# A change to a kernel

A Trainium2 kernel in Tile for eight cores. Each change is traced through the code before it is run; then its result is given, and at the end why.

## The inputs

From the reference program:

~~~python
kernel_name = 'mk_conv_seq_d2_conv_nchw96_r2_13c71b'
~~~

The reference program's inputs, by name, type and shape, before any split over the cores:

~~~text
x: bfloat16 [16, 48, 32, 32]
L0_conv_fc1_w: bfloat16 [48, 48]
L0_conv_fc1_b: bfloat16 [48]
L0_conv_fc1_s: bfloat16 [48]
L0_conv_fc1_t: bfloat16 [48]
L0_conv_ew: bfloat16 [96, 96]
L0_conv_eb: bfloat16 [96]
L0_conv_es: bfloat16 [96]
L0_conv_et: bfloat16 [96]
L0_conv_fc2_w: bfloat16 [48, 96]
L0_conv_fc2_b: bfloat16 [48]
L0_conv_fc2_s: bfloat16 [48]
L0_conv_fc2_t: bfloat16 [48]
L1_conv_w_f: bfloat16 [192, 96, 3, 3]
L1_conv_b_f: bfloat16 [192]
L1_conv_w_b: bfloat16 [192, 96, 3, 3]
L1_conv_b_b: bfloat16 [192]
L1_conv_w_proj: bfloat16 [48, 96]
L1_conv_gamma: bfloat16 [48]
L1_conv_beta: bfloat16 [48]
~~~

## The kernel

This version passes the check below.

~~~python
from contextlib import ExitStack
import numpy as np
from concourse import mybir
import concourse.bass as bass
F32 = mybir.dt.float32
BF = mybir.dt.bfloat16
U32 = mybir.dt.uint32
U16 = mybir.dt.uint16
AF = mybir.ActivationFunctionType
OP = mybir.AluOpType
AX = mybir.AxisListType
def input_shard_spec():
    return {"x": (("core_a", "core_b", "hbm"), None, None, None)}
def _consts():
    p = np.arange(128)
    eye = np.eye(128, dtype=np.float32)
    off = {}
    cols = []
    n = 0
    def put(name, a):
        nonlocal n
        off[name] = (n, n + a.shape[1])
        cols.append(a.astype(np.float32))
        n += a.shape[1]
    put("I", eye)
    put("IH", 0.5 * eye)
    put("IQ", 0.25 * eye)
    i2 = (p[:, None] % 64 == np.arange(64)[None]).astype(np.float32)
    put("I2", i2)
    put("BO", np.where(eye > 0, -4096.0, -0.5 * (p[:, None] // 64 == p[None] // 64)))
    put("MK", np.repeat((p[:, None] % 8 == np.arange(8)[None]).astype(np.float32), 64, axis=1))
    sel = np.zeros((128, 8, 128), np.float32)
    for q in range(128):
        sel[q, (q % 64) // 8, (q // 64) * 64:(q // 64) * 64 + 64] = 1
    nA = n
    put("SEL", sel.reshape(128, 1024))
    r = np.zeros((128, 2, 128), np.float32)
    r[np.arange(48), 0, np.arange(48)] = 1
    r[np.arange(48), 1, 64 + np.arange(48)] = 1
    put("R", r.reshape(128, 256))
    cb = np.concatenate(cols, 1)
    import ml_dtypes
    cb = cb.astype(ml_dtypes.bfloat16)
    cmb = ((p[:, None] % 64 == p[None] % 64) & (p[:, None] % 64 < 48)) / 16.0
    cf = np.concatenate([eye, (p % 64)[:, None], cmb], 1).astype(np.float32)
    return cb, off, cf, nA
def kernel(tc, ins, outs):
    nc = tc.nc
    out = outs[0][:, :, :, :]
    pe, act, dve, pool, sp = nc.tensor, nc.scalar, nc.vector, nc.gpsimd, nc.sync
    ET = mybir.EngineType
    cbn, off, cfn, nA = _consts()
    cbd = nc.inline_tensor(cbn, "kcb")
    cfd = nc.inline_tensor(cfn, "kcf")
    idd = [nc.dram_tensor("idx_scratch%d" % i, (2, 4096), BF) for i in range(2)]
    ins = {k: v[tuple(slice(None) for _ in v.shape)] for k, v in ins.items()}
    x = ins["x"]
    with tc.tile_pool(name="c", bufs=1) as cp, tc.tile_pool(name="w", bufs=2) as wp, \
            tc.tile_pool(name="za", bufs=2, space=bass.MemoryType.PSUM) as zap, \
            tc.tile_pool(name="zb", bufs=2, space=bass.MemoryType.PSUM) as zbp, \
            tc.tile_pool(name="pw", bufs=1, space=bass.MemoryType.PSUM) as pw_pool, \
            tc.tile_pool(name="ps", bufs=3, space=bass.MemoryType.PSUM) as pp, \
            tc.manual_schedule(engines={ET.PE, ET.Activation, ET.DVE, ET.Pool, ET.SP}):
        def ps(name):
            return pp.tile([128, 512], F32, name=name, tag="w")
        def psa(name):
            return zap.tile([128, 512], F32, name=name, tag="za")
        def psb(name):
            return zbp.tile([128, 512], F32, name=name, tag="zb")
        act.preload_act_table_set("sqrt_and_others")
        dm = cp.tile([128, 512], BF, name="dm")
        dve.memset(dm[:], 0.0)
        x2 = cp.tile([96, 2, 32, 32], BF, name="x2")
        xs = x.rearrange("b c h w -> c b (h w)")
        act.dma_start(out=x2[0:48].rearrange("c b h w -> c b (h w)"), in_=xs)
        act.dma_start(out=x2[48:96].rearrange("c b h w -> c b (h w)"), in_=xs)
        cb = cp.tile([128, cbn.shape[1]], BF, name="cb")
        fw = cp.tile([48, 48], BF, name="fw")
        cf = cp.tile([128, cfn.shape[1]], F32, name="cf")
        prm = {}
        def pcol(name, key, rows, n, q=sp):
            t_ = cp.tile([128, 1], BF, name="prm_" + name)
            prm[name] = t_
            if len(rows) == 2:
                dve.memset(t_[:], 0.0)
            for r0 in rows:
                q.dma_start(out=t_[r0:r0 + n], in_=ins[key].unsqueeze(1))
        x1 = cp.tile([128, 32, 2, 34], BF, name="x1")
        hs = cp.tile([128, 32, 2, 34], BF, name="hs")
        WX = cp.tile([128, 3, 4, 128], BF, name="WX")
        WH = cp.tile([128, 3, 4, 128], BF, name="WH")
        BA = cp.tile([128, 2, 8, 2, 96], BF, name="BA")
        WcT = cp.tile([98, 2, 96], BF, name="WcT")
        xw = cp.tile([98, 2, 8, 2, 64], BF, name="xw")
        F = cp.tile([96, 2, 128], BF, name="F")
        PJ = cp.tile([128, 2, 128], BF, name="PJ")
        xn = cp.tile([128, 2, 8, 48], F32, name="xn")
        ysb = cp.tile([128, 4, 2, 4, 32], BF, name="ysb")
        xg = cp.tile([128, 4, 2, 4, 32], BF, name="xg")
        ally = cp.tile([128, 8, 4, 256], BF, name="ally")
        allx = cp.tile([128, 8, 1024], BF, name="allx")
        alls = cp.tile([128, 8, 2], F32, name="alls")
        wpj = cp.tile([48, 128], BF, name="wpj")
        snd = cp.tile([128, 2], F32, name="snd")
        mh = cp.tile([128, 1], F32, name="mh")
        sp.dma_start(out=fw[:], in_=ins["L0_conv_fc1_w"])
        pcol("fs", "L0_conv_fc1_s", (0,), 48)
        pcol("fb", "L0_conv_fc1_b", (0,), 48, pool)
        pcol("ft", "L0_conv_fc1_t", (0,), 48, pool)
        sp.dma_start(out=cb[:, 0:576], in_=cbd[:, 0:576])
        ewt = cp.tile([96, 96], BF, name="ewt")
        sp.dma_start(out=ewt[:], in_=ins["L0_conv_ew"])
        pcol("es", "L0_conv_es", (0,), 96)
        pcol("eb", "L0_conv_eb", (0,), 96)
        pcol("et", "L0_conv_et", (0,), 96)
        wraw = cp.tile([128, 4 * 864], BF, name="wraw")
        for d, k in enumerate(("L1_conv_w_f", "L1_conv_w_b")):
            src = ins[k].rearrange("(g o) i a b -> o g (i a b)", g=4)
            dst = wraw[:].rearrange("p (g f) -> p g f", g=4)
            sp.dma_start(out=dst[64 * d:64 * d + 48], in_=src)
        sp.dma_start(out=cf[:], in_=cfd[:])
        sp.dma_start(out=cb[:, 576:nA], in_=cbd[:, 576:nA])
        sp.dma_start(out=cb[:, nA:], in_=cbd[:, nA:])
        f2w = cp.tile([48, 96], BF, name="f2w")
        sp.dma_start(out=f2w[:], in_=ins["L0_conv_fc2_w"])
        pcol("s2", "L0_conv_fc2_s", (0, 64), 48)
        pcol("b2", "L0_conv_fc2_b", (0, 64), 48)
        pcol("t2", "L0_conv_fc2_t", (0, 64), 48)
        dve.memset(wpj[:], 0.0)
        sp.dma_start(out=wpj[:].rearrange("o (d c) -> o d c", d=2)[:, :, 0:48],
                     in_=ins["L1_conv_w_proj"].rearrange("o (d c) -> o d c", d=2))
        pcol("ga", "L1_conv_gamma", (0, 64), 48)
        pcol("be", "L1_conv_beta", (0, 64), 48)
        def C(name, rows=slice(None)):
            a, b = off[name]
            return cb[rows, a:b]
        def P(name, n=128):
            return prm[name][0:n]
        I = C("I")
        IF = cf[:, 0:128]
        jcol = cf[:, 128:129]
        CMB = cf[:, 129:257]
        warm = pw_pool.tile([128, 512], F32, name="warm")
        def dummy(k=1, n=208):
            for _ in range(k):
                pe.matmul(warm[:, 0:n], lhsT=dm[:, 0:128], rhs=dm[:, 0:n], start=True, stop=True)
        whl = cp.tile([96, 3, 98], BF, name="whl")
        Ts = [None] * 33
        Ts[0] = wp.tile([112, 4, 64], F32, name="T", bufs=3)
        dve.memset(whl[:, 1, 96:98], 0.0)
        dve.memset(Ts[0][:, 3], 0.0)
        AS = [cp.tile([112, 64], F32, name="AS%d" % c) for c in range(2)]
        for c in range(2):
            dve.memset(AS[c][:], 0.0)
        dve.memset(snd[:], 0.0)
        dve.memset(mh[:], 1e-5)
        pool.memset(xw[96:98].rearrange("p a b c d -> p (a b c d)").bitcast(U32), 0x3F803F80)
        pool.memset(F[:].rearrange("p a b -> p (a b)").bitcast(U32), 0)
        pool.memset(PJ[:].rearrange("p a b -> p (a b)").bitcast(U32), 0)
        pool.memset(WX[:].rearrange("p a b c -> p (a b c)").bitcast(U32), 0)
        pool.memset(WH[:].rearrange("p a b c -> p (a b c)").bitcast(U32), 0)
        def pads(t_):
            v_ = t_[:].rearrange("p s b w -> p (s b) w")
            pool.memset(v_[0:128, :, 0:34:33], 0.0)
        dummy(k=22)
        x2v = x2[:].rearrange("c b (wr r) (wc k) -> c b wr r wc k", wr=4, wc=4)
        WR = [(0, 3), (1, 2)]
        def xwcopy(hf, w, fn):
            for b in range(2):
                o_ = xw[0:96, hf, 4 * b:4 * b + 4, w, :].rearrange("p q (r k) -> p r q k", r=8)
                fn(o_, x2v[:, b, WR[hf][w]])
        xwcopy(0, 0, dve.tensor_copy)
        xwcopy(0, 1, act.copy)
        xwcopy(1, 0, pool.tensor_copy)
        xwcopy(1, 1, pool.tensor_copy)
        pls = {}
        def lstm_mm(i, al):
            xh, kw = divmod(i, 3)
            pl = al("pl")
            for g in range(4):
                o0 = g * 864 + xh * 432
                sc = ("IH" if g != 2 else "I") if xh == 0 else ("IQ" if g != 2 else "IH")
                for d in range(2):
                    r = slice(64 * d, 64 * d + 48)
                    src = wraw[r, o0:o0 + 432].rearrange("p (i k) -> p i k", k=9)[:, :, 3 + kw]
                    pe.matmul(pl[r, g * 48:g * 48 + 48], lhsT=src, rhs=C(sc)[r, 64 * d:64 * d + 48], start=True, stop=True)
            pls[i] = pl
        def lstm_ev(i, ds=(0, 1), cp_=None):
            cp_ = cp_ or act.copy
            xh, kw = divmod(i, 3)
            Wd = (WX, WH)[xh]
            plv = pls[i][:, 0:192].rearrange("p (g o) -> p g o", g=4)
            if 0 in ds:
                cp_(Wd[0:48, kw, :, 0:48], plv[0:48])
            if 1 in ds:
                cp_(Wd[64:112, kw, :, 64:112], plv[64:112])
        weffb = cp.tile([48, 49], F32, name="weffb")
        dve.tensor_scalar(weffb[:, 0:48], fw[:], P("fs", 48), None, OP.mult)
        dve.tensor_scalar(weffb[:, 48:49], P("fb", 48), P("fs", 48), P("ft", 48), OP.mult, OP.add)
        whm = cp.tile([48, 98], BF, name="whm")
        dve.tensor_copy(whm[:, 0:48], weffb[:, 0:48])
        dve.tensor_copy(whm[:, 96:97], weffb[:, 48:49])
        dve.tensor_tensor(whm[:, 48:96], weffb[:, 0:48], whm[:, 0:48], OP.subtract)
        dve.tensor_tensor(whm[:, 97:98], weffb[:, 48:49], whm[:, 96:97], OP.subtract)
        pw = ps("pw")
        pe.matmul(pw[0:98, 0:48], lhsT=whm[:], rhs=I[0:48, 0:48], start=True, stop=True)
        W1T = cp.tile([98, 48], BF, name="W1T")
        act.copy(W1T[:], pw[0:98, 0:48])
        for d, k in enumerate(("L1_conv_b_f", "L1_conv_b_b")):
            bsrc = ins[k].rearrange("(u g o) -> u g o", u=1, g=4)
            sp.dma_start(out=WX[48:49, 1, :, 64 * d:64 * d + 48], in_=bsrc)
            sp.dma_start(out=WX[49:50, 1, 2, 64 * d:64 * d + 48], in_=bsrc[:, 2])
        def pair_ap(hf, p, k=98):
            return xw[0:k, hf, p].rearrange("p w n -> p (w n)")
        ss = cp.tile([128, 2, 8], F32, name="ss")
        mx = cp.tile([128, 2, 8], F32, name="mx")
        rn = cp.tile([128, 2, 8], F32, name="rn")
        sqv = cp.tile([128, 2, 8], F32, name="sqv")
        nods, sqs, Dqs, xnTs, Gs = [], [], [], [], [[], []]
        for hf in range(2):
            nd = ps("nd")
            ndv = nd[:, 0:384].rearrange("p (q c) -> p q c", q=8)
            for p in range(8):
                pe.matmul(ndv[:, p], lhsT=pair_ap(hf, p), rhs=W1T[:], start=(p == 0), stop=True, skip_group_check=True)
            nods.append(ndv)
        for hf in range(2):
            sq = wp.tile([128, 384], F32, name="sq")
            act.activation(sq[:], nods[hf], AF.Square)
            sqs.append(sq)
        def norms(hf):
            dve.tensor_reduce(ss[:, hf], sqs[hf][:].rearrange("p (q c) -> p q c", q=8), AX.X, OP.add)
            dve.tensor_scalar(mx[:, hf], ss[:, hf], 1e-24, None, OP.max)
            dve.tensor_scalar(sqv[:, hf], ss[:, hf], 1e24, 1.0, OP.mult, OP.min)
            act.activation(mx[:, hf], mx[:, hf], AF.Sqrt)
            dve.tensor_scalar(sqv[:, hf], sqv[:, hf], 1.0 / 64, None, OP.add)
            Dq = wp.tile([128, 8, 64], BF, name="Dq")
            pool.tensor_tensor(Dq[:], C("I2").unsqueeze(1).to_broadcast([128, 8, 64]),
                               sqv[:, hf].unsqueeze(2).to_broadcast([128, 8, 64]), OP.mult)
            Dqs.append(Dq)
        def normalize(hf):
            dve.reciprocal(rn[:, hf], mx[:, hf])
            for j in range(2):
                q = slice(4 * j, 4 * j + 4)
                dve.tensor_tensor(xn[:, hf, q], nods[hf][:, q], rn[:, hf, q].unsqueeze(2).to_broadcast([128, 4, 48]), OP.mult)
        def transp(hf, js=(0, 1)):
            if len(xnTs) <= hf:
                xnTs.append([[wp.tile([128, 4, 64], F32, name="xnT%d%d" % (j, w)) for w in range(2)] for j in range(2)])
            xnT = xnTs[hf]
            for j in js:
                pts = [(psa, psb)[j]("pt") for w in range(2)]
                for p in range(4):
                    for w in range(2):
                        r = slice(64 * w, 64 * w + 64)
                        ptv = pts[w][:, 0:256].rearrange("p (q n) -> p q n", q=4)
                        pe.matmul(ptv[64 * w:64 * w + 48, p], lhsT=xn[r, hf, 4 * j + p, :], rhs=IF[r, r], start=True, stop=True)
                for w in range(2):
                    r = slice(64 * w, 64 * w + 48)
                    (act.copy if w == 0 or hf == 1 else dve.tensor_copy)(
                        xnT[j][w][r], pts[w][r, 0:256].rearrange("p (q n) -> p q n", q=4))
        def gram_dq(hf, j):
            G = (psb if hf == 1 else ps)("G")
            Gv = G[:, 0:256].rearrange("p (q m) -> p q m", q=4)
            pe.matmul(Gv, lhsT=C("BO"), rhs=Dqs[hf][:, 4 * j:4 * j + 4], start=True, stop=False, skip_group_check=True)
            Gs[hf].append(Gv)
        def gram(hf, j):
            for p in range(4):
                for w in range(2):
                    a = xnTs[hf][j][w][64 * w:64 * w + 48, p]
                    pe.matmul(Gs[hf][j][64 * w:64 * w + 64, p], lhsT=a, rhs=a, start=False, stop=True, skip_group_check=True)
        esb = cp.tile([96, 1], F32, name="esb")
        pe1 = psa("pe1")
        eT = cp.tile([48, 3, 96], F32, name="eT")
        wc = cp.tile([96, 3, 49], F32, name="wc")
        bA = cp.tile([96, 1], F32, name="bA")
        for j in range(2):
            pe.matmul(pe1[0:48, j * 96:j * 96 + 96], lhsT=ewt[:, 48 * j:48 * j + 48], rhs=I[0:96, 0:96], start=True, stop=True)
        esf = cp.tile([96, 1], F32, name="esf")
        pool.tensor_copy(esf[:], P("es", 96))
        pool.tensor_scalar(esb[:], P("eb", 96), P("es", 96), P("et", 96), OP.mult, OP.add)
        act.copy(eT[:, 2], pe1[0:48, 0:96])
        act.copy(eT[:, 1], pe1[0:48, 96:192])
        norms(0)
        dve.tensor_tensor(eT[:, 0], eT[:, 2], eT[:, 1], OP.subtract)
        dummy(k=13)
        lstm_mm(0, psb)
        lstm_ev(0)
        normalize(0)
        pe2 = ps("pe2")
        for j in range(3):
            pe.matmul(pe2[0:96, 49 * j:49 * j + 49], lhsT=eT[:, j], rhs=weffb[:], start=True, stop=True)
        act.activation(wc[:].rearrange("p a b -> p (a b)"), pe2[0:96, 0:147], AF.Identity, scale=esf[:])
        norms(1)
        transp(0, (0,))
        transp(0, (1,))
        normalize(1)
        gram_dq(0, 0)
        gram_dq(0, 1)
        dummy(k=3)
        gram(0, 0)
        gram(0, 1)
        act.preload_act_table_set("gelu_and_others")
        pool.tensor_copy(whl[:, :, 0:48], wc[:, :, 0:48])
        pool.tensor_tensor(whl[:, :, 48:96], wc[:, :, 0:48], whl[:, :, 0:48], OP.subtract)
        pool.tensor_tensor(bA[:], wc[:, 2, 48:49], esb[:], OP.add)
        for j in (0,):
            pool.tensor_copy(whl[:, j, 96:97], bA[:])
            pool.tensor_tensor(whl[:, j, 97:98], bA[:], whl[:, j, 96:97], OP.subtract)
        pool.memset(x1[32:64].rearrange("p a b c -> p (a b c)").bitcast(U32), 0x3F003F00)
        pads(x1)
        ibs, v8s, i8s = [], [], []
        OH1 = cp.tile([128, 8, 512], BF, name="OH1")
        idxB = cp.tile([128, 2, 8, 512], BF, name="idxB")
        Ds = [None, None]
        idxTs = [None, None]
        for hf in range(2):
            v8s.append(cp.tile([128, 8, 8], F32, name="v8_%d" % hf))
            i8s.append(cp.tile([128, 8, 8], U32, name="i8_%d" % hf))
        def topk(hf, p, lag=1):
            if p < 8:
                dve.max(v8s[hf][:, p], Gs[hf][p // 4][:, p % 4])
            if p >= lag:
                dve.max_index(i8s[hf][:, p - lag], v8s[hf][:, p - lag], Gs[hf][(p - lag) // 4][:, (p - lag) % 4])
        ibt, pit = {}, {}
        def idx_ib(hf):
            ibt[hf] = wp.tile([128, 64], BF, name="ib")
            dve.tensor_copy(ibt[hf][:], i8s[hf][:].rearrange("p a b -> p (a b)"))
        def idx_pi(hf):
            pit[hf] = psa("pi")
            for w in range(2):
                r = slice(64 * w, 64 * w + 64)
                pe.matmul(pit[hf][r, 0:64], lhsT=ibt[hf][r, :], rhs=I[r, r], start=True, stop=True)
        def idx_ev(hf):
            idxT = wp.tile([128, 64], BF, name="idxT")
            (dve.tensor_copy if hf == 0 else act.copy)(idxT[:], pit[hf][:, 0:64])
            sp.dma_start(out=idd[hf][:, :].rearrange("w (q n) -> (w q) n", n=64), in_=idxT[:])
            idxTs[hf] = idxT
        def idx_bcast(hf, p0, p1):
            for w in range(2):
                srcd = idd[hf][w:w + 1, 512 * p0:512 * p1].to_broadcast([64, 512 * (p1 - p0)])
                sp.dma_start(out=idxB[64 * w:64 * w + 64, hf, p0:p1].rearrange("p a b -> p (a b)"), in_=srcd)
        def make_D(hf):
            D = wp.tile([128, 8, 64], BF, name="D")
            dve.tensor_tensor(D[:], idxTs[hf][:].unsqueeze(1).to_broadcast([128, 8, 64]),
                              C("MK").rearrange("p (a b) -> p a b", a=8), OP.mult)
            Ds[hf] = D
        pf = [None]
        def fc2_weights():
            f2s = cp.tile([48, 96], BF, name="f2s")
            pool.tensor_scalar(f2s[:], f2w[:], P("s2", 48), None, OP.mult)
            pf = psa("pf")
            pe.matmul(pf[0:96, 0:48], lhsT=f2s[:], rhs=I[0:48, 0:48], start=True, stop=True)
            act.copy(F[:, 0, 0:48], pf[0:96, 0:48])
            act.copy(F[:, 1, 64:112], pf[0:96, 0:48])
        be2 = cp.tile([112, 1], F32, name="be2")
        def proj_weights():
            pj = ps("pj")
            pe.matmul(pj[:, 0:48], lhsT=wpj[:], rhs=C("IH")[0:48, 0:48], start=True, stop=True)
            act.copy(PJ[0:48, 0, 0:48], pj[0:48, 0:48])
            act.copy(PJ[64:112, 0, 64:112], pj[64:112, 0:48])
            dve.tensor_copy(PJ[0:48, 1, 64:112], pj[0:48, 0:48])
            dve.tensor_copy(PJ[64:112, 1, 0:48], pj[64:112, 0:48])
        for p in range(10):
            topk(0, p, 2)
        pads(hs)
        pool.memset(ysb[96:128].rearrange("p a b c d -> p (a b c d)").bitcast(U32), 0)
        transp(1, (0,))
        transp(1, (1,))
        pe3 = psa("pe3")
        for j in range(2):
            pe.matmul(pe3[0:98, 96 * j:96 * j + 96], lhsT=whl[:, j], rhs=I[0:96, 0:96], start=True, stop=True)
        act.copy(WcT[:], pe3[0:98, 0:192].rearrange("p (a b) -> p a b", a=2))
        lstm_mm(1, psa)
        lstm_ev(1)
        gram_dq(1, 0)
        gram(1, 0)
        def half_ops(hf, modes):
            ops = []
            st = {}
            def add(eng, cost, fn, *a):
                ops.append((eng, cost, fn, a))
            hm = wp.tile([96, 8, 2, 64], BF, name="hm")
            hmT = wp.tile([128, 8, 96], BF, name="hmT")
            bts = {}
            def bt_mm(q, al=None):
                pb = (al or psa)("pbt")
                for p in range(2):
                    pe.matmul(pb[:, p * 192:p * 192 + 192], lhsT=pair_ap(hf, 2 * q + p), rhs=WcT[:].rearrange("p a b -> p (a b)"), start=True, stop=True)
                bts[q] = pb
            def bt_ev(q, eng=None):
                (eng or act.copy)(BA[:, hf, 2 * q:2 * q + 2].rearrange("p a c b -> p (a c b)"), bts[q][:, 0:384])
            def oh_mm(p):
                pb = (psa, ps)[hf]("pbc")
                pe.matmul(pb[:], lhsT=C("SEL")[:, 128 * p:128 * p + 128], rhs=Ds[hf][:].rearrange("p a b -> p (a b)"), start=True, stop=True)
                st["pbc", p] = pb
            def oh_ev(p):
                if modes[p] == "P":
                    OH = wp.tile([128, 512], BF, name="OH", bufs=4)
                    dve.tensor_scalar(OH[:], st["pbc", p][:], jcol, None, OP.is_equal)
                elif modes[p] == "S":
                    OH = wp.tile([128, 512], BF, name="OH", bufs=4)
                    dve.tensor_scalar(OH[:], idxB[:, hf, p], jcol, None, OP.is_equal)
                else:
                    OH = OH1[:, p]
                    pool.tensor_scalar(OH, idxB[:, hf, p], jcol, None, OP.is_equal)
                st["OH", p] = OH
            def pgv(p, h):
                if ("pg", p, h) not in st:
                    ns = 5 - h
                    st["pg", p, h] = ps("pg")[:, 0:96 * ns].rearrange("p (s o) -> p s o", s=ns)
                return st["pg", p, h]
            def a_mm(p, h):
                o_ = pgv(p, h)
                for w in range(2):
                    r = slice(64 * w, 64 * w + 64)
                    pe.matmul(o_[r], lhsT=C("I2")[r], rhs=BA[r, hf, p, 0].unsqueeze(1).to_broadcast([64, 5 - h, 96]),
                              start=(h == 0), stop=True, skip_group_check=True)
            def g_mm(p, h):
                o_ = pgv(p, h)
                for k in range(5 - h):
                    for w in range(2):
                        r = slice(64 * w, 64 * w + 64)
                        kk = 4 * h + k
                        lhs = C("I2")[r] if k == 4 else st["OH", p][r, 64 * kk:64 * kk + 64]
                        pe.matmul(o_[r, k], lhsT=lhs, rhs=BA[r, hf, p, 1], start=(h == 1 and k == 0), stop=True, skip_group_check=True)
            def pair_mm(p):
                a_mm(p, 0)
                g_mm(p, 0)
                g_mm(p, 1)
                a_mm(p, 1)
            def gelu(p, h):
                if p % 2 == 0 and h == 0:
                    st["gl", p // 2] = wp.tile([128, 2, 9, 96], BF, name="gl", bufs=3)
                act.activation(st["gl", p // 2][:, p % 2, (0, 5)[h]:(5, 9)[h]], st["pg", p, h], AF.Gelu)
            def tree(p0, n, lvl):
                gl = st["gl", p0 // 2][:, p0 % 2:p0 % 2 + n]
                o_ = hmT[:, p0:p0 + n]
                if lvl == 0:
                    t1 = st["t1"] = wp.tile([128, n, 4, 96], BF, name="t1_%d" % n)
                    dve.tensor_tensor(t1[:], gl[:, :, 0:4], gl[:, :, 5:9], OP.max)
                elif lvl == 1:
                    t1 = st["t1"]
                    t2 = st["t2"] = wp.tile([128, n, 2, 96], BF, name="t2_%d" % n)
                    dve.tensor_tensor(t2[:], t1[:, :, 0:2], t1[:, :, 2:4], OP.max)
                elif lvl == 2:
                    t2 = st["t2"]
                    dve.tensor_tensor(o_, t2[:, :, 0], t2[:, :, 1], OP.max)
                else:
                    dve.tensor_tensor(o_, o_, gl[:, :, 4], OP.max)
            def tree1(p, step):
                gl = st["gl", p // 2][:, p % 2]
                o_ = hmT[:, p]
                if step == "a1":
                    a1 = st["a1"] = wp.tile([128, 2, 96], BF, name="a1")
                    dve.tensor_tensor(a1[:], gl[:, 0:2], gl[:, 2:4], OP.max)
                elif step == "a2":
                    a2 = st["a2"] = wp.tile([128, 96], BF, name="a2")
                    dve.tensor_tensor(a2[:], st["a1"][:, 0], st["a1"][:, 1], OP.max)
                elif step == "a3":
                    dve.tensor_tensor(o_, st["a2"][:], gl[:, 4], OP.max)
                elif step == "b1":
                    b1 = st["b1"] = wp.tile([128, 2, 96], BF, name="b1")
                    dve.tensor_tensor(b1[:], gl[:, 5:7], gl[:, 7:9], OP.max)
                elif step == "b2":
                    b2 = st["b2"] = wp.tile([128, 96], BF, name="b2")
                    dve.tensor_tensor(b2[:], st["b1"][:, 0], st["b1"][:, 1], OP.max)
                else:
                    dve.tensor_tensor(o_, o_, st["b2"][:], OP.max)
            def hm_mm(b, p0=0, p1=4):
                st["hp", b, p0] = hp = psb("hp")
                for p in range(p0, p1):
                    pe.matmul(hp[0:96, 128 * p:128 * p + 128], lhsT=hmT[:, 4 * b + p], rhs=I, start=(p == p0), stop=True, skip_group_check=True)
            def hm_ev(b, p0=0, p1=4, eng=None):
                (eng or act.copy)(hm[:, 4 * b + p0:4 * b + p1], st["hp", b, p0][0:96, 128 * p0:128 * p1].rearrange("p (a w n) -> p a w n", a=p1 - p0, w=2))
            def po_ap(sw, k, b, p0=0, p1=4):
                if ("po", sw, k) not in st:
                    st["po", sw, k] = ps("po")
                return st["po", sw, k][:, 256 * b + 64 * p0:256 * b + 64 * p1].rearrange("p (q n) -> p q n", q=p1 - p0)
            def fc2_r(sw, k, b):
                pe.matmul(po_ap(sw, k, b), lhsT=C("R")[0:96, 128 * k:128 * k + 128],
                          rhs=xw[0:96, hf, 4 * b:4 * b + 4, k ^ sw], start=(b == 0), stop=False, skip_group_check=True)
            def fc2_f(sw, k, b, p0=0, p1=4):
                pe.matmul(po_ap(sw, k, b, p0, p1), lhsT=F[:, k], rhs=hm[:, 4 * b + p0:4 * b + p1, k ^ sw],
                          start=False, stop=True, skip_group_check=True)
            def fc2(sw, b, kk=None):
                for k in (range(2) if kk is None else (kk,)):
                    fc2_r(sw, k, b)
                    fc2_f(sw, k, b)
            def fc2_ev(sw, k, b, h=None, src=None, on_act=None):
                wr = WR[hf][k ^ sw]
                rows = slice(64 * k, 64 * k + 48)
                src = (st["po", sw, k][:, 256 * b:256 * b + 256] if src is None else src)[rows].rearrange("p (q r k) -> p r q k", q=4, r=8)
                if k == 0:
                    dst = x1[rows, 8 * wr:8 * wr + 8, b, 1:33]
                else:
                    s0 = 31 - 8 * wr
                    dst = x1[rows, s0 - 7:s0 + 1, b, 1:33]
                    src = src[:, ::-1]
                dst = dst.rearrange("p r (q k) -> p r q k", q=4)
                if h is not None:
                    dst, src = dst[:, 4 * h:4 * h + 4], src[:, 4 * h:4 * h + 4]
                if k == 0 if on_act is None else on_act:
                    act.activation(dst, src, AF.Identity, bias=be2[rows])
                else:
                    dve.tensor_scalar(dst, src, be2[rows], None, OP.add)
            return locals()
        def run(ops):
            for eng, cost, fn, a in ops:
                fn(*a)
        H0 = half_ops(0, "PPPPSSSS")
        H1 = half_ops(1, "SSSSSSSS")
        H = H0
        idx_ib(0)
        idx_pi(0)
        gram_dq(1, 1)
        gram(1, 1)
        H["bt_mm"](0, ps)
        H["bt_ev"](0)
        idx_ev(0)
        idx_bcast(0, 4, 8)
        make_D(0)
        H["oh_mm"](0)
        H["oh_mm"](1)
        topk(1, 0, 2)
        topk(1, 1, 2)
        topk(1, 2, 2)
        H["oh_ev"](0)
        H["a_mm"](0, 0)
        lstm_mm(2, ps)
        lstm_ev(2)
        H["oh_ev"](1)
        topk(1, 3, 2)
        topk(1, 4, 2)
        topk(1, 5, 2)
        for p in range(8):
            H["g_mm"](p, 0)
            H["gelu"](p, 0)
            H["g_mm"](p, 1)
            H["a_mm"](p, 1)
            H["gelu"](p, 1)
            if p + 1 < 8:
                H["a_mm"](p + 1, 0)
            if p in (2, 4, 6):
                H["tree"](p - 2, 2, 1)
            if p == 0:
                H["oh_mm"](2)
            if p < 3:
                H["bt_mm"](p + 1)
                H["bt_ev"](p + 1)
            if p in (5, 6):
                H1["bt_mm"](p - 5)
                H1["bt_ev"](p - 5)
            if p == 1:
                H["oh_mm"](3)
            if p + 2 < 8 and p != 2:
                H["oh_ev"](p + 2)
            if p == 1:
                topk(1, 6, 2)
                topk(1, 7, 2)
                H["oh_ev"](4)
                topk(1, 8, 2)
                topk(1, 9, 2)
                idx_ib(1)
            if p == 3:
                idx_pi(1)
                idx_ev(1)
                idx_bcast(1, 0, 2)
                idx_bcast(1, 2, 8)
            if p == 4:
                lstm_mm(3, psb)
                lstm_ev(3)
            if p in (2, 4, 6):
                H["tree"](p - 2, 2, 2)
                H["tree"](p - 2, 2, 3)
            if p in (1, 3, 5):
                H["tree"](p - 1, 2, 0)
            if p == 4:
                fc2_weights()
                pool.tensor_scalar(be2[:], P("b2", 112), P("s2", 112), P("t2", 112), OP.mult, OP.add)
            if p == 6:
                for l in range(4):
                    H["tree"](p, 1, l)
                H["hm_mm"](0)
                H["hm_ev"](0)
            if p == 7:
                for l in ("a1", "a2", "b1", "a3", "b2", "c"):
                    H["tree1"](p, l)
                H1["oh_ev"](0)
                dummy(k=4)
                H["hm_mm"](1, 0, 3)
                H["hm_ev"](1, 0, 3)
                for k in range(2):
                    H["fc2_r"](0, k, 0)
                    H["fc2_f"](0, k, 0)
                    H["fc2_r"](0, k, 1)
        lstm_mm(4, psb)
        H["hm_mm"](1, 3, 4)
        H["fc2_ev"](0, 0, 0)
        H["hm_ev"](1, 3, 4)
        H["fc2_ev"](0, 1, 0)
        H1["a_mm"](0, 0)
        H["fc2_f"](0, 0, 1)
        H["fc2_f"](0, 1, 1)
        H1["g_mm"](0, 0)
        H["fc2_ev"](0, 0, 1, 0)
        H["fc2_ev"](0, 1, 1, 0)
        H1["oh_ev"](1)
        lstm_ev(4, (0, 1), dve.tensor_copy)
        peq = [[] for _ in range(40)]
        slB = [[] for _ in range(40)]
        slA = [[] for _ in range(40)]
        slO = [[] for _ in range(40)]
        late = [[] for _ in range(40)]
        def H1f(name, *a):
            return lambda: H1[name](*a)
        slU = [[] for _ in range(40)]
        pos = {}
        def fmm(Hh, b, sw, k, p0=0, p1=4):
            o_ = pos[sw, b][:, 256 * k + 64 * p0:256 * k + 64 * p1].rearrange("p (q n) -> p q n", q=p1 - p0)
            pe.matmul(o_, lhsT=F[:, k], rhs=Hh["hm"][:, 4 * b + p0:4 * b + p1, k ^ sw], start=False, stop=True, skip_group_check=True)
        def rmm(Hh, b, sw, k):
            if k == 0:
                pos[sw, b] = ps("po")
            o_ = pos[sw, b][:, 256 * k:256 * k + 256].rearrange("p (q n) -> p q n", q=4)
            pe.matmul(o_, lhsT=C("R")[0:96, 128 * k:128 * k + 128], rhs=xw[0:96, Hh["hf"], 4 * b:4 * b + 4, k ^ sw],
                      start=(k == 0), stop=False, skip_group_check=True)
        def fev(Hh, b, sw, k, h=None, on_act=None):
            Hh["fc2_ev"](sw, k, b, h, pos[sw, b][:, 256 * k:256 * k + 256], on_act)
        for t in range(7):
            p = t + 1
            if t == 5:
                peq[t] += [H1f("hm_mm", 0)]
            if t + 2 < 8:
                peq[t] += [H1f("pair_mm", t + 2)]
            if t == 0:
                slB[t] += [H1f("oh_ev", 2)]
                slA[t] += [H1f("gelu", 0, 1), H1f("gelu", 1, 0), H1f("gelu", 1, 1)]
            else:
                slO[t] += [H1f("gelu", p, 0)]
                slA[t] += [H1f("gelu", p, 1)]
            if t + 3 < 8:
                slB[t] += [H1f("oh_ev", t + 3)]
            if p in (1, 3, 5):
                slA[t] += [H1f("tree", p - 1, 2, 0), H1f("tree", p - 1, 2, 1)]
                slA[t + 1] += [H1f("tree", p - 1, 2, 2), H1f("tree", p - 1, 2, 3)]
        for q in (2, 3):
            peq[q - 1].append(H1f("bt_mm", q, psb))
            slA[q - 1].append(H1f("bt_ev", q))
        slA[5] += [H1f("hm_ev", 0), H1f("tree", 6, 1, 0), H1f("tree", 6, 1, 1)]
        slU[6] += [H1f("tree", 6, 1, 2)]
        slB[6] += [H1f("hm_ev", 1, 0, 2, dve.tensor_copy)]
        slA[6] += [lambda: fev(H1, 0, 0, 0), H1f("tree", 6, 1, 3)] + [H1f("tree1", 7, l) for l in ("a1", "a2", "b1", "a3", "b2", "c")]
        slB[7] += [lambda: fev(H1, 0, 0, 1, None, True)]
        for k in range(2):
            peq[6] += [lambda k=k: rmm(H1, 0, 0, k), lambda k=k: fmm(H1, 0, 0, k)]
        peq[6] += [H1f("hm_mm", 1, 0, 2)]
        for k in range(2):
            peq[6] += [lambda k=k: rmm(H1, 1, 0, k)]
        peq[6] += [lambda: dummy(k=3)]
        def step7_pe():
            for k in range(2):
                fmm(H1, 1, 0, k, 0, 2)
            dummy(k=3)
        peq[7] += [step7_pe]
        st6 = cp.tile([112, 4, 6], F32, name="st6")
        yp = None
        yq = warm[:, 256:512]
        BW = "p (b w) -> p b w"
        GORD = "figo"
        GW = {"i": 0, "f": 1, "g": 2, "o": 3}
        za = {}
        zb = {}
        def xpart(u, part):
            if part == 0:
                za[u] = zap.tile([128, 2, 3, 64], F32, name="za", tag="za")
            elif u % 4 == 0:
                zb[u // 4] = zbp.tile([128, 8, 64], F32, name="zb", tag="zb")
            for gi in ((0, 1), (2, 3))[part]:
                if gi < 3:
                    o_ = za[u][:, :, gi]
                    st_ = gi == 0
                else:
                    o_ = zb[u // 4][:, 2 * (u % 4):2 * (u % 4) + 2]
                    st_ = u % 4 == 0
                for kw in (1, 0, 2):
                    pe.matmul(o_.rearrange("p s (b w) -> p s b w", b=2), lhsT=WX[0:112, kw, GW[GORD[gi]]],
                              rhs=x1[0:112, 2 * u:2 * u + 2, :, kw:kw + 32], start=(kw == 1 and st_), stop=False, skip_group_check=True)
        def proj(t):
            nonlocal yp
            s = t - 16
            if s % 4 == 0:
                yp = ps("yp")
            ymm(yp[:, 64 * (s % 4):64 * (s % 4) + 64], t)
        def ymm(dst, t):
            yv = dst.rearrange("p (b w) -> p b w", b=2)
            pe.matmul(yv, lhsT=PJ[0:112, 0], rhs=hs[0:112, t, :, 1:33], start=True, stop=False, skip_group_check=True)
            pe.matmul(yv, lhsT=PJ[0:112, 1], rhs=hs[0:112, 31 - t, :, 1:33], start=False, stop=True, skip_group_check=True)
        def yevac(c, d, y_=None):
            src = (yp if y_ is None else y_)[:, 0:256].rearrange("p (s b w) -> p b s w", s=4, b=2)
            if d == 0:
                act.copy(ysb[0:64, c], src[0:64])
            else:
                act.copy(ysb[64:112, c], src[64:112, :, ::-1])
        def ybn(c, bn=None):
            dve.bn_stats(st6[:, c], ysb[0:112, c].rearrange("p b s w -> p (b s w)") if bn is None else bn[0:112, 0:256])
        ccx = ExitStack()
        cc = None
        def ysend(c):
            cc.remote_dma_broadcast_einops(ally[0:64, :, c], ysb[0:64, c].rearrange("p b s w -> p (b s w)"), remote_sem=cc.sems[c], repeat="R p f -> S p R f")
            cc.remote_dma_broadcast_einops(ally[64:128, :, 3 - c], ysb[64:128, c].rearrange("p b s w -> p (b s w)"), remote_sem=cc.sems[c], repeat="R p f -> S p R f")
        TS = 8
        fb_, ig_, ob_ = {}, {}, {}
        BS = [cp.tile([112, 64], F32, name="BS%d" % c) for c in range(2)]
        CS = [[cp.tile([112, 64], F32, name="CS%d%d" % (c, k)) for k in range(2)] for c in range(2)]
        def banks(c):
            fb_[c] = (psa, ps)[c]("zF")
            ig_[c] = (psa, ps)[c]("zI")
            ob_[c] = psb("zO")
        def gates(c):
            return (fb_[c][:, 0:32], True), (ig_[c][:, 0:32], True), (ig_[c][:, 32:64], False), (ob_[c][:, 0:32], True)
        def xpart2(c, t, gs=(0, 1, 2, 3)):
            for gi, (o_, st_) in enumerate(gates(c)):
                if gi not in gs:
                    continue
                for kw in (1, 0, 2):
                    pe.matmul(o_, lhsT=WX[0:112, kw, GW["figo"[gi]]], rhs=x1[0:112, t, c, kw:kw + 32],
                              start=(kw == 1 and st_), stop=False, skip_group_check=True)
        def hpart(c, t):
            for gi, (o_, st_) in enumerate(gates(c)):
                for kw in range(3):
                    pe.matmul(o_, lhsT=WH[0:112, kw, GW["figo"[gi]]], rhs=hs[0:112, t - 1, c, kw:kw + 32],
                              start=False, stop=(kw == 2), skip_group_check=True)
        fts, ots, ths = {}, {}, {}
        def c_f(c, t):
            fts[c] = wp.tile([112, 32], F32, name="ft%d" % c)
            act.activation(fts[c][:], fb_[c][0:112, 0:32], AF.Sigmoid, scale=2.0)
        def c_i(c, t):
            act.activation(AS[c][:, 1:64:2], ig_[c][0:112, 0:32], AF.Sigmoid, scale=2.0)
        def c_go(c, t):
            ots[c] = wp.tile([112, 32], F32, name="ot%d" % c)
            act.activation(BS[c][:, 0:64:2], ig_[c][0:112, 32:64], AF.Tanh)
            act.activation(ots[c][:], ob_[c][0:112, 0:32], AF.Sigmoid, scale=2.0)
        def c_gates(c, t):
            c_f(c, t)
            c_i(c, t)
            c_go(c, t)
        def c_u(c, t):
            if t == TS:
                dve.scalar_tensor_tensor(BS[c][:, 1:64:2], Ts[TS][:, 3, 32 * c:32 * c + 32], 0.5, fts[c][:], OP.mult, OP.mult)
            else:
                dve.tensor_tensor(BS[c][:, 1:64:2], CS[c][(t - 1) % 2][:, 1:64:2], fts[c][:], OP.mult)
        def c_c(c, t):
            dve.tensor_tensor_scan(CS[c][t % 2][:], AS[c][:], BS[c][:], 0.0, OP.mult, OP.add)
        def c_th(c, t):
            ths[c] = wp.tile([112, 32], F32, name="th%d" % c)
            act.activation(ths[c][:], CS[c][t % 2][:, 1:64:2], AF.Tanh)
        def c_hs(c, t):
            dve.scalar_tensor_tensor(hs[0:112, t, c, 1:33], ots[c][:], 2.0, ths[c][:], OP.mult, OP.mult)
        def send_x():
            nonlocal cc
            pool.memset(xg[32:64].rearrange("p c b s w -> p (c b s w)").bitcast(U32), 0)
            pool.memset(xg[96:128].rearrange("p c b s w -> p (c b s w)").bitcast(U32), 0)
            for b in range(2):
                pool.tensor_copy(xg[0:48, :, b], x1[0:48, 16:32, b, 1:33].rearrange("p (c s) w -> p c s w", c=4))
                pool.tensor_copy(xg[64:112, :, b], x1[64:112, 31:15:-1, b, 1:33].rearrange("p (c s) w -> p c s w", c=4))
            cc = ccx.enter_context(tc.collective(replica_groups=[list(range(8))], shared_outs=[ally[:], allx[:], alls[:]], sems=6))
            cc.remote_dma_broadcast_einops(allx[:], xg[:].rearrange("p c b s w -> p (c b s w)"), remote_sem=cc.sems[5], repeat="R p f -> S p R f")
        xpart(0, 0)
        xpart(0, 1)
        H["fc2_ev"](0, 0, 1, 1)
        H["fc2_ev"](0, 1, 1, 1)
        H1["gelu"](0, 0)
        H1["oh_ev"](2)
        lstm_mm(5, psb)
        H1["g_mm"](0, 1)
        H1["a_mm"](0, 1)
        H1["a_mm"](1, 0)
        H1["g_mm"](1, 0)
        H1["g_mm"](1, 1)
        H1["a_mm"](1, 1)
        for t in range(TS):
            z = za[t // 2][:, t % 2]
            zo = zb[t // 8][:, t % 8]
            if t > 0:
                for gi in range(4):
                    for kw in range(3):
                        pe.matmul((z[:, gi] if gi < 3 else zo).rearrange(BW, b=2), lhsT=WH[0:112, kw, GW[GORD[gi]]], rhs=hs[0:112, t - 1, :, kw:kw + 32],
                                  start=False, stop=(kw == 2), skip_group_check=True)
            u = t // 2 + 1
            if u < 4:
                xpart(u, t % 2)
            for f in peq[t]:
                f()
            T = Ts[t]
            og = wp.tile([112, 64], F32, name="og")
            act.activation(T[:, 0:3], z[0:112], AF.Tanh)
            if t == 0:
                act.activation(og[:], zo[0:112], AF.Tanh)
                lstm_ev(5)
            for f in slO[t]:
                f()
            if t > 0:
                act.activation(og[:], zo[0:112], AF.Tanh)
            uv = wp.tile([112, 2, 64], F32, name="uv")
            dve.scalar_tensor_tensor(uv[:], T[:, 0:2], 1.0, T[:, 3:1:-1], OP.add, OP.mult)
            for f in slU[t]:
                f()
            Ts[t + 1] = wp.tile([112, 4, 64], F32, name="T", bufs=3)
            dve.scalar_tensor_tensor(Ts[t + 1][:, 3], uv[:, 0], 0.5, uv[:, 1], OP.mult, OP.add)
            for f in slB[t]:
                f()
            th = wp.tile([112, 64], F32, name="th")
            act.activation(th[:], Ts[t + 1][:, 3], AF.Tanh, scale=0.5)
            dve.scalar_tensor_tensor(hs[0:112, t, :, 1:33], og[:].rearrange(BW, b=2), 1.0, th[:].rearrange(BW, b=2), OP.add, OP.mult)
            for f in slA[t]:
                f()
        H1["hm_mm"](1, 2, 4)
        banks(0)
        xpart2(0, TS)
        H1["hm_ev"](1, 2, 4)
        act.preload_act_table_set("sigmoid_and_others")
        dummy(k=3)
        for k in range(2):
            fmm(H1, 1, 0, k, 2, 4)
        fa = [[] for _ in range(40)]
        fb = [[] for _ in range(40)]
        fp = [[] for _ in range(40)]
        fd = [[] for _ in range(40)]
        def late_mm(Hh, b, k):
            rmm(Hh, b, 1, k)
            fmm(Hh, b, 1, k)
        def late_ev(Hh, b, k, h):
            fev(Hh, b, 1, k, h)
        for j, (Hh, b) in enumerate(((H1, 0), (H1, 1), (H0, 0), (H0, 1))):
            t0 = 9 + 3 * j
            fp[t0] += [lambda Hh=Hh, b=b: late_mm(Hh, b, 0)]
            fp[t0 + 1] += [lambda Hh=Hh, b=b: late_mm(Hh, b, 1)]
            fd[t0 + 1] += [lambda Hh=Hh, b=b: late_ev(Hh, b, 1, None)]
            fa[t0 + 2] += [lambda Hh=Hh, b=b: late_ev(Hh, b, 0, None)]
        for c in range(3):
            t0 = 21 + 3 * c
            r0 = 16 + 4 * c
            fp[t0] += [lambda r=r0: proj(r), lambda r=r0 + 1: proj(r)]
            fp[t0 + 1] += [lambda r=r0 + 2: proj(r), lambda r=r0 + 3: proj(r)]
            fa[t0 + 2] += [lambda c=c: yevac(c, 0)]
            fd[t0 + 2] += [lambda c=c: yevac(c, 1)]
            fb[t0 + 2] += [lambda c=c: ysend(c)]
            fd[t0 + 3] += [lambda c=c: ybn(c)]
        fb[8] += [proj_weights]
        fb[21] += [send_x]
        for t in range(TS, 32):
            hpart(0, t)
            if t == TS:
                for h in range(2):
                    for k in (1, 0):
                        fev(H1, 1, 0, k, h, False)
                dummy(k=4)
                banks(1)
                xpart2(1, t, (0, 1, 2))
            xpart2(1, t, (3,))
            c_gates(0, t)
            c_u(0, t)
            for f in fp[t]:
                f()
            dummy(k=1)
            for f in fa[t]:
                f()
            hpart(1, t)
            c_c(0, t)
            if t < 31:
                xpart2(0, t + 1)
            c_f(1, t)
            c_i(1, t)
            c_u(1, t)
            c_th(0, t)
            c_hs(0, t)
            c_go(1, t)
            c_c(1, t)
            if t > 28:
                ymm(yq[:, 64 * (t - 29):64 * (t - 29) + 64], t - 1)
            dummy(k=1)
            if t < 31:
                xpart2(1, t + 1, (0, 1, 2))
            for f in fd[t]:
                f()
            c_th(1, t)
            c_hs(1, t)
            for f in fb[t]:
                f()
        ymm(yq[:, 192:256], 31)
        yevac(3, 0, yq)
        ybn(3, yq)
        yevac(3, 1, yq)
        act.preload_act_table_set("sqrt_and_others")
        mv = cp.tile([112, 2], F32, name="mv")
        dve.bn_aggr(mv[:], st6[:])
        dve.tensor_copy(snd[0:112, 0:1], mv[:, 0:1])
        dve.scalar_tensor_tensor(snd[0:112, 1:2], mv[:, 0:1], mv[:, 0:1], mv[:, 1:2], OP.mult, OP.add)
        cc.remote_dma_broadcast_einops(alls[:], snd[:], remote_sem=cc.sems[4], repeat="R p f -> S p R f")
        ysend(3)
        cc.wait_inc(cc.sems[5], 16, acquire=[allx[:]])
        cc.wait_inc(cc.sems[4], 16, acquire=[alls[:]])
        for c in range(4):
            cc.wait_inc(cc.sems[c], 32, acquire=[ally[0:64, :, c], ally[64:128, :, 3 - c]])
        ccx.close()
        ssum = cp.tile([128, 2], F32, name="ssum")
        dve.tensor_reduce(ssum[:], alls[:].rearrange("p r f -> p f r"), AX.X, OP.add)
        pst = ps("pst")
        pe.matmul(pst[:, 0:2], lhsT=CMB, rhs=ssum[:], start=True, stop=True)
        va = cp.tile([128, 4], F32, name="va")
        sb = cp.tile([128, 2], F32, name="sb")
        dve.tensor_scalar(va[:, 1:2], pst[:, 0:1], pst[:, 0:1], pst[:, 1:2], OP.mult, OP.subtract)
        dve.tensor_scalar(va[:, 3:4], pst[:, 0:1], -1.0, P("ga"), OP.mult, OP.mult)
        act.activation(va[:, 2:3], va[:, 1:2], AF.Sqrt, scale=-1.0, bias=mh[:])
        dve.reciprocal(va[:, 2:3], va[:, 2:3])
        dve.scalar_tensor_tensor(sb[:, 1:2], va[:, 3:4], va[:, 2:3], P("be"), OP.mult, OP.add)
        dve.tensor_tensor(sb[:, 0:1], va[:, 2:3], P("ga"), OP.mult)
        ov = out.rearrange("(r b) c h w -> c r b (h w)", r=8)
        yrs, frs, yts = {}, {}, {}
        def fin_act(r):
            yrs[r] = wp.tile([112, 1024], BF, name="yr", bufs=5)
            act.activation(yrs[r][:], ally[0:112, r].rearrange("p c f -> p (c f)"), AF.Relu, scale=sb[0:112, 0:1], bias=sb[0:112, 1:2])
        def fin_dve(r):
            yt = wp.tile([112, 1024], BF, name="yt", bufs=2)
            yrs[r] = wp.tile([112, 1024], BF, name="yrd", bufs=2)
            dve.tensor_scalar(yt[:], ally[0:112, r].rearrange("p c f -> p (c f)"), sb[0:112, 0:1], sb[0:112, 1:2], OP.mult, OP.add)
            yts[r] = yt
        def fin_relu(r):
            dve.tensor_scalar(yrs[r][:], yts[r][:], 0.0, None, OP.max)
        def fin_add(r, eng):
            fr = frs.get(r // 2)
            if fr is None:
                fr = frs[r // 2] = cp.tile([112, 2, 2, 16, 32], BF, name="fr%d" % (r // 2))
            eng.tensor_tensor(fr[:, r % 2].rearrange("p b (c s) w -> p c b (s w)", c=4), yrs[r][:].rearrange("p (c b f) -> p c b f", c=4, b=2),
                              allx[0:112, r].rearrange("p (c b f) -> p c b f", c=4, b=2), OP.add)
        def fin_out(r0, n, q=sp):
            src = frs[r0 // 2][:, r0 % 2:r0 % 2 + n]
            for d in range(2):
                dst = out[2 * r0:2 * r0 + 2 * n, :, 16 - 16 * d:32 - 16 * d, :].rearrange("b c h w -> c b (h w)")
                (sp, q)[d].dma_start(out=dst, in_=src[64 * d:64 * d + 48].rearrange("p r b s w -> p (r b) (s w)"))
        fin_act(1)
        fin_act(4)
        fin_dve(0)
        fin_relu(0)
        fin_add(0, dve)
        fin_out(0, 1, act)
        fin_act(3)
        fin_dve(2)
        fin_add(1, dve)
        fin_out(1, 1, act)
        fin_act(5)
        fin_add(4, pool)
        fin_relu(2)
        fin_dve(6)
        fin_add(2, dve)
        fin_out(2, 1, act)
        fin_act(7)
        fin_add(3, dve)
        fin_out(3, 1, act)
        fin_relu(6)
        fin_add(5, dve)
        fin_out(4, 2, act)
        fin_add(6, dve)
        fin_out(6, 1, act)
        fin_add(7, dve)
        fin_out(7, 1, act)
~~~

## The check

Each version is built for the chip and then run in the instruction-level simulator with its race detector on. The run must end, and the outputs must be finite and agree with the reference within bounds. A version can fail by a data race, a semaphore race, a deadlock, NaN or inf, wrong values, a read of memory that it has not written, or a refusal by the build. The simulator fills memory that was never written with NaN and refuses most reads of bytes that still belong to an earlier tile. Tile gives a tile its slot at its first write; tiles of one tag take their slots in the order in which the code first writes them, while other ready work may be reordered; a deadlock over slots is found when the kernel is built.

## Change 1, to the kernel above

~~~diff
--- before.py
+++ after.py
@@ -601,6 +601,7 @@
         H["fc2_f"](0, 0, 1)
         H["fc2_f"](0, 1, 1)
         H1["g_mm"](0, 0)
+        H1["bt_mm"](2)
         H["fc2_ev"](0, 0, 1, 0)
         H["fc2_ev"](0, 1, 1, 0)
         H1["oh_ev"](1)
@@ -625,40 +626,40 @@
                       start=(k == 0), stop=False, skip_group_check=True)
         def fev(Hh, b, sw, k, h=None, on_act=None):
             Hh["fc2_ev"](sw, k, b, h, pos[sw, b][:, 256 * k:256 * k + 256], on_act)
-        for t in range(7):
+        slA[0] += [H1f("oh_ev", 2), H1f("gelu", 0, 1), H1f("gelu", 1, 0), H1f("oh_ev", 3)]
+        slA[1] += [H1f("gelu", 1, 1)]
+        peq[1] += [H1f("g_mm", 1, 1), H1f("a_mm", 1, 1)]
+        for t in range(1, 7):
             p = t + 1
+            u, r = divmod(t, 2)
+            if t == 1:
+                peq[t] += [lambda: xpart(1, 0), lambda: xpart(1, 1)]
+            elif t < 6:
+                peq[t] += [lambda u=u, r=r: xpart(u + 1, r)]
             if t == 5:
                 peq[t] += [H1f("hm_mm", 0)]
-            if t + 2 < 8:
-                peq[t] += [H1f("pair_mm", t + 2)]
-            if t == 0:
-                slB[t] += [H1f("oh_ev", 2)]
-                slA[t] += [H1f("gelu", 0, 1), H1f("gelu", 1, 0), H1f("gelu", 1, 1)]
-            else:
-                slO[t] += [H1f("gelu", p, 0)]
-                slA[t] += [H1f("gelu", p, 1)]
-            if t + 3 < 8:
-                slB[t] += [H1f("oh_ev", t + 3)]
-            if p in (1, 3, 5):
-                slA[t] += [H1f("tree", p - 1, 2, 0), H1f("tree", p - 1, 2, 1)]
-                slA[t + 1] += [H1f("tree", p - 1, 2, 2), H1f("tree", p - 1, 2, 3)]
-        for q in (2, 3):
-            peq[q - 1].append(H1f("bt_mm", q, psb))
-            slA[q - 1].append(H1f("bt_ev", q))
-        slA[5] += [H1f("hm_ev", 0), H1f("tree", 6, 1, 0), H1f("tree", 6, 1, 1)]
-        slU[6] += [H1f("tree", 6, 1, 2)]
-        slB[6] += [H1f("hm_ev", 1, 0, 2, dve.tensor_copy)]
-        slA[6] += [lambda: fev(H1, 0, 0, 0), H1f("tree", 6, 1, 3)] + [H1f("tree1", 7, l) for l in ("a1", "a2", "b1", "a3", "b2", "c")]
-        slB[7] += [lambda: fev(H1, 0, 0, 1, None, True)]
+            peq[t] += [H1f("pair_mm", p)]
+            slA[t] += [H1f("gelu", p, 0), H1f("gelu", p, 1)]
+            if 2 <= t and t + 2 < 8:
+                slB[t] += [H1f("oh_ev", t + 2)]
+            if t in (1, 2, 4):
+                p0 = {1: 0, 2: 2, 4: 4}[t]
+                slA[t] += [H1f("tree", p0, 2, 0)]
+        for t, p0 in ((2, 0), (3, 2), (5, 4)):
+            slA[t] = [H1f("tree", p0, 2, l) for l in (1, 2, 3)] + slA[t]
+        peq[2].append(H1f("bt_mm", 3, psb))
+        slB[3].insert(0, H1f("bt_ev", 3))
+        slA[5] += [H1f("tree", 6, 1, 0), H1f("tree", 6, 1, 1)]
+        slB[6] += [H1f("hm_ev", 0), H1f("tree", 6, 1, 2)]
+        slA[6] = [H1f("tree", 6, 1, 3)] + slA[6] + [lambda: fev(H1, 0, 0, 0, None, False)] + [H1f("tree1", 7, l) for l in ("a1", "a2", "a3", "b1", "b2")]
+        slU[7] += [H1f("tree1", 7, "c")]
+        slB[7] += [lambda: fev(H1, 0, 0, 1, None, True), H1f("hm_ev", 1, 0, 2, dve.tensor_copy)]
         for k in range(2):
             peq[6] += [lambda k=k: rmm(H1, 0, 0, k), lambda k=k: fmm(H1, 0, 0, k)]
         peq[6] += [H1f("hm_mm", 1, 0, 2)]
         for k in range(2):
             peq[6] += [lambda k=k: rmm(H1, 1, 0, k)]
-        peq[6] += [lambda: dummy(k=3)]
         def step7_pe():
-            for k in range(2):
-                fmm(H1, 1, 0, k, 0, 2)
             dummy(k=3)
         peq[7] += [step7_pe]
         st6 = cp.tile([112, 4, 6], F32, name="st6")
@@ -769,14 +770,12 @@
         H["fc2_ev"](0, 0, 1, 1)
         H["fc2_ev"](0, 1, 1, 1)
         H1["gelu"](0, 0)
-        H1["oh_ev"](2)
+        H1["bt_ev"](2)
         lstm_mm(5, psb)
         H1["g_mm"](0, 1)
         H1["a_mm"](0, 1)
         H1["a_mm"](1, 0)
         H1["g_mm"](1, 0)
-        H1["g_mm"](1, 1)
-        H1["a_mm"](1, 1)
         for t in range(TS):
             z = za[t // 2][:, t % 2]
             zo = zb[t // 8][:, t % 8]
@@ -785,9 +784,6 @@
                     for kw in range(3):
                         pe.matmul((z[:, gi] if gi < 3 else zo).rearrange(BW, b=2), lhsT=WH[0:112, kw, GW[GORD[gi]]], rhs=hs[0:112, t - 1, :, kw:kw + 32],
                                   start=False, stop=(kw == 2), skip_group_check=True)
-            u = t // 2 + 1
-            if u < 4:
-                xpart(u, t % 2)
             for f in peq[t]:
                 f()
             T = Ts[t]
@@ -795,7 +791,7 @@
             act.activation(T[:, 0:3], z[0:112], AF.Tanh)
             if t == 0:
                 act.activation(og[:], zo[0:112], AF.Tanh)
-                lstm_ev(5)
+                lstm_ev(5, (0,))
             for f in slO[t]:
                 f()
             if t > 0:
@@ -808,6 +804,8 @@
             dve.scalar_tensor_tensor(Ts[t + 1][:, 3], uv[:, 0], 0.5, uv[:, 1], OP.mult, OP.add)
             for f in slB[t]:
                 f()
+            if t == 0:
+                lstm_ev(5, (1,), dve.tensor_copy)
             th = wp.tile([112, 64], F32, name="th")
             act.activation(th[:], Ts[t + 1][:, 3], AF.Tanh, scale=0.5)
             dve.scalar_tensor_tensor(hs[0:112, t, :, 1:33], og[:].rearrange(BW, b=2), 1.0, th[:].rearrange(BW, b=2), OP.add, OP.mult)
@@ -820,7 +818,7 @@
         act.preload_act_table_set("sigmoid_and_others")
         dummy(k=3)
         for k in range(2):
-            fmm(H1, 1, 0, k, 2, 4)
+            fmm(H1, 1, 0, k)
         fa = [[] for _ in range(40)]
         fb = [[] for _ in range(40)]
         fp = [[] for _ in range(40)]
~~~

### Trace

1. Diff inventory, in order.
   - `H1["bt_mm"](2)` is added after `H1["g_mm"](0, 0)`. It allocates a PSUM tile of tag `za` (`psa`).
   - The slot lists are rebuilt. `slA[0]` and `slA[1]` take `oh_ev` and `gelu`; `peq[1]` takes `g_mm(1,1)` and `a_mm(1,1)`; `xpart` moves into `peq[1..5]` (tags `za`, `zb`).
   - `pair_mm(t+1)` replaces `pair_mm(t+2)` (tag `w`), and the gelus and trees are re-placed.
   - `bt_mm(3, psb)` goes to `peq[2]` and `bt_ev(3)` to `slB[3]`.
   - `hm_ev(0)` moves from `slA[5]` to `slB[6]`, and `hm_ev(1,0,2)` from `slB[6]` to `slB[7]`. `fev(H1,0,0,0)` moves to DVE.
   - `step7_pe` loses its two `fmm` calls, and the later `fmm(H1, 1, 0, k, 2, 4)` becomes the full range.
   - Before the loop, `oh_ev(2)` becomes `bt_ev(2)`, and `g_mm(1,1)` and `a_mm(1,1)` are removed. Inside it, the old `xpart` call is removed.
   - `lstm_ev(5)` is split into an ACT half and a DVE half.

2. Does the new `za` tile upset the two `za` slots? The order of first writes is H1 `bts[0]` (p=5), `bts[1]` (p=6), `bts[2]`, `za[0]`, `za[1]`. `bt_ev(0)` and `bt_ev(1)` come in the same trips as their matmuls, so `bts[2]` and `za[0]` find free slots. `za[1]` follows in `peq[1]`, and its slot is released by `bt_ev(2)`, an ACT copy before the loop. This closes.

3. Do the moved `xpart` calls arrive in time? t=1 runs (1,0) and (1,1); t=2 gives divmod (1,0), so `xpart(2,0)`; t=3 `xpart(2,1)`; t=4 `xpart(3,0)`; t=5 `xpart(3,1)`. `z = za[t // 2]` first needs u=1 at t=2, u=2 at t=4 and u=3 at t=6, each complete one trip earlier. `za[2]` at t=2 reuses the slot of `za[0]`, last read by the tanh of t=1; `za[3]` at t=4 reuses `za[1]`, last read at t=3. In `zb[0]` only u=0 has `start=True`, so later columns meet clear bits and overwrite, as the Trainium skill's PSUM page states. The x1 rows read are 0 to 7, written by H0's `fc2_ev`. Closed.

4. Are BA columns and OH tiles ready? `bt_ev(2)` fills pairs 4 and 5 before the loop, and `pair_mm(4)` is at t=3. `bt_ev(3)` fills 6 and 7 at t=3, and `pair_mm(6)` is at t=5. `oh_ev(2)` and `oh_ev(3)` are in `slA[0]`, while `pair_mm(2)` and `pair_mm(3)` are at t=1 and t=2. `oh_ev(4)` to `oh_ev(7)` are in `slB[2]` to `slB[5]`, for `pair_mm` at t=3 to t=6. OH has four buffers: OH 4 takes the slot of OH 0, whose last reader is `g_mm(0,1)` before the loop. Closed.

5. Tag `w`, three slots. Before the loop `pg(0,0)`, `pg(0,1)` and `pg(1,0)` are live in turn. At t=1 `pg(1,1)` takes the slot freed by `gelu(0,0)`, and `pg(2,0)` and `pg(2,1)` take those freed by `gelu(0,1)` and `gelu(1,0)` in `slA[0]`. In a middle trip, t=3, `pg(4,0)` needs `gelu(2,1)` and `pg(4,1)` needs `gelu(3,0)`, both in the slA lists of t=1 and t=2. At t=6 come `pg(7,0)`, `pg(7,1)`, `po(0,0)`, and then `po` for b=1, which waits for `gelu(7,0)` in `slA[6]`. That ACT work depends on the gate matmuls issued ahead of `peq[6]`, so no cycle arises here.

6. Split `lstm_ev(5)`: ACT copies partitions 0:48 and DVE 64:112 of one PSUM tile at t=0. These are different quadrants, which the skill's PSUM page allows at the same time. WH kw=2 is first read at t=1, after both copies in code order. Closed.

7. Tag `zb`: `zb[0]` holds one slot through t=7. The other goes to `lstm_mm(5)` (evacuated t=0), `bt_mm(3)` (t=2, evacuated t=3), `hm_mm(0)` (t=5), and `hm_mm(1,0,2)` in `peq[6]`. The last needs `hm_ev(0)`, now in `slB[6]`. ACT reaches it after the t=6 tanhs, whose inputs are earlier on PE, so that slot alone would resolve.

8. Who writes `hm` before `fmm` reads it? The unchanged lines put `lambda k=k: fmm(H1, 0, 0, k)` in `peq[6]`. `fmm` has `rhs=Hh["hm"][:, 4 * b + p0:4 * b + p1, k ^ sw]`; with b=0, p0=0, p1=4 it reads `hm[:, 0:4, k]` of H1. The only writer of pairs 0 to 3 is `hm_ev(0)`, i.e. `(eng or act.copy)(hm[:, 4 * b + p0:4 * b + p1], ...)`. The passing code calls it in `slA[5]`, one trip ahead. The new code calls it in `slB[6]`.

9. Order within trip t=6: the loop runs `for f in peq[t]` first, then slO, slU, and only then slB. So both `fmm(H1,0,0,0)` and `fmm(H1,0,0,1)` are traced before `hm_ev(0)`. Could an earlier write exist under this name? `hm` is made once in each `half_ops`, with tag `hm` and two buffers; H0 and H1 have separate tiles. There is no memset of it, and `hm_ev(1,0,2)` (`slB[7]`) and `hm_ev(1,2,4)` (after the loop) come later still. The `fmm` is therefore a read with no earlier write to depend on. Dependencies follow the code's order, so the later copy is held behind the matmul rather than the reverse. The tile does not even have its slot, which arrives at first write.

10. Remaining places. `hm_mm(0)` at t=5 reads hmT 0 to 3, completed in `slA[2]` and `slA[3]`. `hm_mm(1,0,2)` reads hmT 4 and 5, completed in `slA[5]`. The full `fmm(H1,1,0,k)` follows both `hm_ev(1,...)` calls. `tree1` step "c" in `slU[7]` precedes `hm_mm(1,2,4)`. All these close.

11. Weighing: the one fault is the read of H1's `hm[:, 0:4]` in `peq[6]` ahead of its only writer in `slB[6]`, and it holds on every schedule. The forecast is a refused read of never-written memory. NaN through x1 would be the consequence if it were let through, and a slot deadlock is a less likely form of the same fault.

Verdict before the run: it reads memory that it has not written, or goes out of bounds (chance of passing: 3 in 100).

### Result

The version read memory that it had not written, or went out of bounds.

~~~text
concourse.bass_interp.WorkerFailure: Worker process crashed during simulation: 1 (exit code 1), 2 (exit code 1), 3 (exit code 1), 4 (exit code 1), 5 (exit code 1), 6 (exit code 1), 7 (exit code 1), 8 (exit code 1)
Worker 1 raised RuntimeError: Attempt to read data for sbuf tensor hm_476 (id: 79) accessed memory that's uninitialized
(The other workers' errors are in this exception's `raised`, and on stderr.)
~~~

## Trying a fix

Steps 8 and 9 found this fault: the uninitialized hm_476 is H1's hm, read by fmm in peq[6] before the hm_ev(0) in slB[6]. A repair must write pairs 0 to 3 first; slA[5] follows hm_mm(0) and leaves the later consumers in place.

~~~diff
--- before.py
+++ after.py
@@ -650,6 +650,6 @@
         peq[2].append(H1f("bt_mm", 3, psb))
         slB[3].insert(0, H1f("bt_ev", 3))
-        slA[5] += [H1f("tree", 6, 1, 0), H1f("tree", 6, 1, 1)]
-        slB[6] += [H1f("hm_ev", 0), H1f("tree", 6, 1, 2)]
+        slA[5] += [H1f("hm_ev", 0), H1f("tree", 6, 1, 0), H1f("tree", 6, 1, 1)]
+        slB[6] += [H1f("tree", 6, 1, 2)]
         slA[6] = [H1f("tree", 6, 1, 3)] + slA[6] + [lambda: fev(H1, 0, 0, 0, None, False)] + [H1f("tree1", 7, l) for l in ("a1", "a2", "a3", "b1", "b2")]
         slU[7] += [H1f("tree1", 7, "c")]
~~~

The copy now follows hm_mm(0) in peq[5] and precedes both fmm calls in peq[6], and it frees the zb slot before hm_mm(1, 0, 2). No tile is added. Pairs 4 to 7 are copied before the full-range fmm after the loop. The main risk is a fault elsewhere in the rebuilt lists that the first one hid, such as a slot wait around the po tiles; their waits appear acyclic. Chance of passing: 90 in 100.

The patched version passed the check.

The run confirms that the earlier copy is enough and that no second fault was hidden in the rebuilt lists; the patched version was not run on a chip. It is a cure: both `fmm` reads now depend on a real write. It gives up one part of the change, the move of `hm_ev(0)` out of `slA[5]`. By the code, the readers could instead be moved behind `hm_ev(0)` in `slB[6]`, ahead of `fev` in `slA[6]`.

## Why change 1 failed

The rule comes from the code and the message: a read traced before every writer of the bytes it reads has nothing to wait for. Before change 1 `hm_ev(0)` stood in `slA[5]`, a trip ahead, and that protected the same `peq[6]` lines.

By the code a chip would be harmed too (not run): the matmul would multiply whatever the slot holds, and `fev(H1, 0, 0, 0, None, False)` carries that into `x1`.

The trace in hindsight. The forecast was right, and steps 8 and 9 decided it. Recounted and sound: the `w` slot chain of step 5 (`pg(4,0)` after `gelu(2,1)`, `pg(4,1)` after `gelu(3,0)`), the `xpart` trips of step 3, and the `zb` turns of step 7. The result settles step 11's doubt between a refused read and a slot deadlock: the build gave a program, and the simulator refused the read.

To carry over. When work is moved between per-trip lists that run in a fixed order within the trip, check for each moved evacuation that every reader of the bytes it writes, the ones left in place included, is still traced after it: in a later trip, in a later list of the same trip, or further on in the same list.
